# A change to a kernel

A Trainium2 kernel in Tile for eight cores. Each change is traced through the code before it is run; then its result is given, and at the end why.

## The inputs

From the reference program:

~~~python
kernel_name = 'mk_flamingo_gated_d1_seqx_r4_60c537'
~~~

The reference program's inputs, by name, type and shape, before any split over the cores:

~~~text
x: bfloat16 [4, 512, 256]
ctx_512: bfloat16 [4, 512, 128]
g_xattn: bfloat16 [1]
g_ffn: bfloat16 [1]
L0_xattn_Wk: bfloat16 [256, 256]
L0_xattn_bk: bfloat16 [256]
L0_xattn_Wq: bfloat16 [256, 256]
L0_xattn_bq: bfloat16 [256]
L0_xattn_Wv: bfloat16 [256, 256]
L0_xattn_bv: bfloat16 [256]
L0_xattn_Wck: bfloat16 [128, 256]
L0_xattn_bck: bfloat16 [256]
L0_xattn_Wcq: bfloat16 [256, 256]
L0_xattn_bcq: bfloat16 [256]
L0_xattn_Wcv: bfloat16 [128, 256]
L0_xattn_bcv: bfloat16 [256]
L0_xattn_Wp: bfloat16 [256, 256]
L0_xattn_bp: bfloat16 [256]
L0_ffn_Wg: bfloat16 [256, 8]
L0_ffn_Ws1: bfloat16 [256, 512]
L0_ffn_Ws3: bfloat16 [256, 512]
L0_ffn_Ws2: bfloat16 [512, 256]
L0_ffn_We1: bfloat16 [8, 256, 512]
L0_ffn_We3: bfloat16 [8, 256, 512]
L0_ffn_We2: bfloat16 [8, 512, 256]
~~~

## The kernel

This version passes the check below.

~~~python
from contextlib import ExitStack
import concourse.bass as bass
import concourse.tile as tile
from concourse import dve_ops, mybir
from concourse.expressions import RuntimeValue
from concourse.libnrt import ArmIdentity, TRN2_NUM_CORES_PER_NODE, get_dma_mask_from_physical
from concourse.masks import make_identity
BF = mybir.dt.bfloat16
HF = mybir.dt.float16
F32 = mybir.dt.float32
I32 = mybir.dt.int32
AF = mybir.ActivationFunctionType
OP = mybir.AluOpType
AX = mybir.AxisListType
ds = bass.ds
EPS = 1e-5
def input_shard_spec():
    return {
        "x": (("core_a", "core_b"), None, None),
        "ctx_512": (("core_a", "core_b"), None, None),
    }
def kernel(tc, ins, outs):
    nc = tc.nc
    x, ctx = ins["x"][:], ins["ctx_512"][:]
    out = outs[0][:]
    pid = nc.partition_id()
    par = pid % 2
    W = {k.replace("L0_xattn_", "").replace("L0_ffn_", ""): v[:] for k, v in ins.items()}
    with (
        tc.sbuf_pool(name="const", bufs=1) as cp,
        tc.sbuf_pool(name="work", bufs=1) as wp,
        tc.sbuf_pool(name="rot", bufs=3) as rp,
    ):
        def ctile(shape, dt, name):
            return cp.tile(shape, dt, name=name)
        stack = ExitStack()
        stack.enter_context(tc.manual_schedule())
        ppool = ExitStack()
        pp = ppool.enter_context(tc.psum_pool(name="ps", bufs=1))
        def big(shape, dt, name):
            return pp.tile(shape, dt, name=name, tag="big", bufs=3)
        xs = ctile([128, 4, 256], BF, "xs")
        xv = x[0].rearrange("(j p) d -> p j d", p=128)
        cs = ctile([128, 4, 128], BF, "cs")
        nc.sync.dma_start(out=xs[:, 0:2], in_=xv[:, 0:2])
        nc.scalar.dma_start(out=xs[:, 2:4], in_=xv[:, 2:4])
        nc.sync.dma_start(out=cs[:], in_=ctx[0].rearrange("(j p) d -> p j d", p=128))
        def loadw(name, kt, n, eng):
            t = ctile([128, kt, n], BF, "w" + name)
            eng.dma_start(out=t[:], in_=W[name].rearrange("(k p) n -> p k n", p=128))
            return t
        wck = loadw("Wck", 1, 256, nc.scalar)
        wcv = loadw("Wcv", 1, 256, nc.scalar)
        wcq = loadw("Wcq", 2, 256, nc.sync)
        wq = loadw("Wq", 2, 256, nc.sync)
        wk = loadw("Wk", 2, 256, nc.sync)
        wv = loadw("Wv", 2, 256, nc.sync)
        xo = ctile([128, 2, 256], BF, "xo")
        nc.sync.dma_start(out=xo[:], in_=x[0].rearrange("(q p t) d -> t p q d", q=2, t=2)[ds(par, 1)].rearrange("t p q d -> (t p) q d"))
        wpj = loadw("Wp", 2, 256, nc.sync)
        wg = loadw("Wg", 2, 8, nc.sync)
        w1, w3, w2 = [None] * 9, [None] * 9, [None] * 9
        for e in range(9):
            if e == 0:
                s1, s3, s2 = W["Ws1"], W["Ws3"], W["Ws2"]
            else:
                s1, s3, s2 = W["We1"][e - 1], W["We3"][e - 1], W["We2"][e - 1]
            w1[e] = ctile([128, 2, 512], BF, f"w1_{e}")
            w3[e] = ctile([128, 2, 512], BF, f"w3_{e}")
            w2[e] = ctile([128, 4, 256], BF, f"w2_{e}")
            nc.sync.dma_start(out=w1[e][:], in_=s1.rearrange("(k p) n -> p k n", p=128))
            nc.sync.dma_start(out=w3[e][:], in_=s3.rearrange("(k p) n -> p k n", p=128))
            nc.sync.dma_start(out=w2[e][:], in_=s2.rearrange("(k p) n -> p k n", p=128))
        wz = ctile([128, 512], HF, "wz")
        nc.vector.memset(wz[:], 0.0)
        epst = ctile([128, 1], F32, "epst")
        nc.vector.memset(epst[:], EPS)
        dume = ctile([128, 1], F32, "dume")
        nc.scalar.activation(dume[:], epst[:], AF.Exp)
        mhalf = ctile([128, 4], F32, "mhalf")
        nc.vector.memset(mhalf[:], -0.5)
        ones_row = ctile([1, 256], HF, "ones_row")
        nc.vector.memset(ones_row[:], 1.0)
        identb = ctile([128, 128], BF, "identb")
        ident = ctile([128, 128], HF, "ident")
        for t in (identb, ident):
            nc.gpsimd.memset(t[:], 0.0)
            nc.gpsimd.affine_select(out=t[:], in_=t[:], compare_op=OP.not_equal, fill=1.0, base=0, pattern=[[-1, 128]], channel_multiplier=1)
        pm_i = ctile([128, 2], I32, "pm_i")
        nc.gpsimd.iota(pm_i[:], pattern=[[0, 2]], base=0, channel_multiplier=1)
        qcol = ctile([128, 2, 2], BF, "qcol")
        for i, n in enumerate(["bcq", "bq"]):
            nc.gpsimd.dma_start(out=qcol[:, i], in_=W[n].rearrange("(m p) -> p m", p=128), allow_slow_non_contiguous=True)
        va = wp.tile([128, 4, 16, 17], HF, name="va")
        vca = wp.tile([128, 4, 16, 17], HF, name="vca")
        nc.gpsimd.memset(vca[:, :, :, 16:17], 1.0)
        nc.gpsimd.memset(va[:, :, :, 16:17], 1.0)
        warm = pp.tile([128, 512], F32, name="warm", tag="acc1")
        def keep_warm(n):
            for _ in range(n):
                nc.tensor.matmul(warm[:], wz[:, 0:128], wz[:], start=True, stop=True)
        keep_warm(8)
        def ln_stats(src, n, tagp, tiles=False, wp=wp):
            st = wp.tile([128, n, 6], F32, name=tagp + "st")
            mv = wp.tile([128, n, 2], F32, name=tagp + "mv")
            ve = wp.tile([128, n], F32, name=tagp + "ve")
            rs = wp.tile([128, n], F32, name=tagp + "rs")
            for j in range(n):
                nc.vector.bn_stats(st[:, j], src[j] if tiles else src[:, j])
            for j in range(n):
                nc.vector.bn_aggr(mv[:, j], st[:, j])
            nc.vector.tensor_scalar(ve[:], mv[:, :, 1], EPS, None, op0=OP.add)
            nc.gpsimd.tensor_tensor(rs[:], ve[:], mhalf[:, 0:n], op=OP.pow)
            return mv, rs
        def ln_apply(dst, src, j, mv, rs, eng):
            eng.tensor_scalar(dst[:, j], src[:, j], mv[:, j, 0:1], rs[:, j:j + 1], op0=OP.subtract, op1=OP.mult)
        xn = wp.tile([128, 4, 256], HF, name="xn")
        xnT = wp.tile([128, 2, 4, 128], HF, name="xnT")
        cT = wp.tile([128, 4, 128], BF, name="cT")
        kT = wp.tile([128, 2, 512], HF, name="kT")
        kcT = wp.tile([128, 2, 512], HF, name="kcT")
        qm = wp.tile([128, 2, 2, 256], HF, name="qm")
        qcm = wp.tile([128, 2, 2, 256], HF, name="qcm")
        tpc = big([128, 4, 128], BF, "tpc")
        for j in range(4):
            nc.tensor.transpose(tpc[:, j], cs[:, j], identb[:])
        keep_warm(2)
        nc.scalar.copy(cT[:], tpc[:])
        pkc = big([128, 2, 512], F32, "pkc")
        for m in range(2):
            nc.tensor.matmul(pkc[:, m], wck[:, 0, 128 * m:128 * m + 128], cT[:].rearrange("p j t -> p (j t)"), start=True, stop=True)
        pmb = ctile([128, 2], I32, "pmb")
        nc.vector.tensor_scalar(pmb[:], pm_i[:], 4, 1, op0=OP.logical_shift_right, op1=OP.bitwise_and)
        pm = ctile([128, 2], F32, "pm")
        nc.vector.tensor_scalar(pm[:, 0:1], pmb[:, 0:1], 0.0, None, op0=OP.is_equal)
        nc.vector.tensor_scalar(pm[:, 1:2], pmb[:, 1:2], 1.0, None, op0=OP.is_equal)
        mv1, rs1 = ln_stats(xs, 4, "a")
        tri = ctile([128, 128], BF, "tri")
        nc.gpsimd.memset(tri[:], 1.0)
        nc.gpsimd.affine_select(out=tri[:], in_=tri[:], compare_op=OP.is_ge, fill=0.0, base=0, pattern=[[1, 128]], channel_multiplier=-1)
        mask = tri[:].rearrange("k (q t) -> k t q", t=2)[:, ds(par, 1), :]
        podd = {kb: [wp.tile([128, 2, 2, 256], BF, name=f"pod{kb}{i}") for i in range(2)] for kb in (1, 3)}
        for kb in (1, 3):
            for i in range(2):
                nc.gpsimd.memset(podd[kb][i][:, :, :, 64 * kb - 64:64 * kb], 0.0)
        ustr = ctile([128, 128], HF, "ustr")
        nc.gpsimd.memset(ustr[:], 1.0)
        nc.gpsimd.affine_select(out=ustr[:], in_=ustr[:], compare_op=OP.is_gt, fill=0.0, base=0, pattern=[[1, 128]], channel_multiplier=-1)
        ones_sq = ctile([128, 128], HF, "ones_sq")
        nc.gpsimd.memset(ones_sq[:], 1.0)
        iotaf = ctile([128, 513], HF, "iotaf")
        nc.gpsimd.iota(iotaf[:], pattern=[[1, 513]], base=0, channel_multiplier=0, allow_small_or_imprecise_dtypes=True)
        iota8 = ctile([128, 8], F32, "iota8")
        nc.gpsimd.iota(iota8[:], pattern=[[1, 8]], base=0, channel_multiplier=0, allow_small_or_imprecise_dtypes=True)
        ones8 = ctile([128, 8], F32, "ones8")
        nc.gpsimd.memset(ones8[:], 1.0)
        gcol = ctile([128, 2], BF, "gcol")
        nc.gpsimd.dma_start(out=gcol[:, 0:1], in_=W["g_xattn"].unsqueeze(0).to_broadcast([128, 1]), allow_slow_non_contiguous=True)
        nc.gpsimd.dma_start(out=gcol[:, 1:2], in_=W["g_ffn"].unsqueeze(0).to_broadcast([128, 1]), allow_slow_non_contiguous=True)
        bcol = ctile([128, 2, 2], BF, "bcol")
        for i, n in enumerate(["bv", "bcv"]):
            nc.gpsimd.dma_start(out=bcol[:, i, :], in_=W[n].rearrange("(m p) -> p m", p=128), allow_slow_non_contiguous=True)
        bprow = ctile([1, 256], BF, "bprow")
        nc.gpsimd.dma_start(out=bprow[:], in_=W["bp"].unsqueeze(0))
        nc.scalar.copy(kcT[:], pkc[:])
        pvc = big([128, 4, 256], F32, "pvc")
        for j in range(4):
            nc.tensor.matmul(pvc[:, j], cT[:, j], wcv[:, 0], start=True, stop=True)
        keep_warm(2)
        for j in range(4):
            ln_apply(xn, xs, j, mv1, rs1, nc.vector)
        for jj in range(2):
            tpx = pp.tile([128, 2, 2, 128], HF, name="tpx0", tag="acc0") if jj == 0 else big([128, 2, 2, 128], HF, "tpx1")
            for j in range(2):
                for k in range(2):
                    nc.tensor.transpose(tpx[:, k, j], xn[:, 2 * jj + j, 128 * k:128 * k + 128], ident[:])
            (nc.vector.tensor_copy if jj == 1 else nc.scalar.copy)(xnT[:, :, 2 * jj:2 * jj + 2], tpx[:])
        nc.scalar.copy(vca[:, 0:2, :, 0:16], pvc[:, 0:2].rearrange("p j (h d) -> p j h d", h=16))
        nc.scalar.copy(vca[:, 2:4, :, 0:16], pvc[:, 2:4].rearrange("p j (h d) -> p j h d", h=16))
        def qmm(w, bi, m, p):
            for k in range(2):
                nc.tensor.matmul(p, w[:, k, 128 * m:128 * m + 128], xnT[:, k].rearrange("p j (i t) -> p t (j i)", t=2)[:, ds(par, 1), :], start=(k == 0), stop=(k == 1))
        def qevac(dst, bi, m, p):
            nc.vector.scalar_tensor_tensor(dst[:, :, m], p.unsqueeze(1).to_broadcast([128, 2, 256]), qcolf[:, bi, m:m + 1], pm[:].unsqueeze(2).to_broadcast([128, 2, 256]), op0=OP.add, op1=OP.mult)
        qcolf = ctile([128, 2, 2], F32, "qcolf")
        nc.vector.tensor_copy(qcolf[:], qcol[:])
        pqc = big([128, 2, 512], F32, "pqc")
        for m in range(2):
            qmm(wcq, 0, m, pqc[:, m, 0:256])
        pqs = pp.tile([128, 2, 256], F32, name="pqs", tag="acc1")
        for m in range(2):
            qmm(wq, 1, m, pqs[:, m])
        for m in range(2):
            qevac(qcm, 0, m, pqc[:, m, 0:256])
        tg = ctile([128, 2], F32, "tg")
        def kmm(m, k, p):
            nc.tensor.matmul(p, wk[:, k, 128 * m:128 * m + 128], xnT[:, k].rearrange("p j t -> p (j t)"), start=(k == 0), stop=(k == 1))
        pk0 = big([128, 512], F32, "pk0")
        for k in range(2):
            kmm(0, k, pk0[:])
        nc.scalar.copy(kT[:, 0], pk0[:])
        late = {}
        def kproj1(k):
            if k == 0:
                late["k"] = pp.tile([128, 512], F32, name="pk1", tag="acc1")
            kmm(1, k, late["k"][:])
            if k == 1:
                nc.vector.tensor_copy(kT[:, 1], late["k"][:])
        def vproj(j):
            if j % 2 == 0:
                late["v"] = pp.tile([128, 2, 256], F32, name="pv", tag="acc1")
            p = late["v"]
            for k in range(2):
                nc.tensor.matmul(p[:, j % 2], xnT[:, k, j], wv[:, k], start=(k == 0), stop=(k == 1))
            if j % 2:
                nc.vector.tensor_copy(va[:, j - 1:j + 1, :, 0:16], p[:].rearrange("p j (h d) -> p j h d", h=16))
        for m in range(2):
            qevac(qm, 1, m, pqs[:, m])
        hooks = {i: [] for i in range(33)}
        for j in range(4):
            hooks[j].append(lambda j=j: vproj(j))
        for k in range(2):
            hooks[17 + k].append(lambda k=k: kproj1(k))
        cni = wp.tile([1, 8], I32, name="cni")
        ofi = wp.tile([1, 8], I32, name="ofi")
        def shape_loader(eng, strides):
            nm = eng.engine.name
            regs = [eng.alloc_register(f"cnt{nm}{i}") for i in range(8)]
            const = {}
            for v in (1, 2, *strides):
                if v and v not in const:
                    const[v] = eng.alloc_register(f"k{v}{nm}")
                    eng.reg_mov(const[v], v)
            one = (const[1], const[1])
            sh = [[eng.shape_register(8 * k + i) for i in range(8)] for k in range(len(strides))]
            def load(i):
                eng.load(regs[i:i + 4], cni[0:1, i:i + 4])
                for k, st in enumerate(strides):
                    row = (const[st], const[2]) if st else one
                    eng.move_shape(sh[k][i:i + 4], [[(const[1], r), row, one, one] for r in regs[i:i + 4]])
            return *sh, load
        psh, pload = shape_loader(nc.tensor, (0,))
        vsh, vsh2, vload = shape_loader(nc.vector, (256, 260))
        ash, ash2, aload = shape_loader(nc.scalar, (256, 260))
        aofr = [nc.scalar.alloc_register(f"yoff{i}") for i in range(8)]
        aof = [RuntimeValue.of_register_unchecked(r, min_val=0, max_val=512) for r in aofr]
        aof7r = nc.vector.alloc_register("yoff7v")
        aof7 = RuntimeValue.of_register_unchecked(aof7r, min_val=0, max_val=512)
        lmin = wp.tile([1, 1], F32, name="lmin")
        flag = wp.tile([1, 1], I32, name="flag")
        okg = wp.tile([128, 64], F32, name="okg")
        okl = wp.tile([128, 64], F32, name="okl")
        okh = wp.tile([128, 64], HF, name="okh")
        state = {}
        def ffn(po, big, close_psum, scope, sp, mine, fast):
            x1 = sp.tile([128, 2, 256], F32, name="x1")
            xn2 = sp.tile([128, 2, 256], HF, name="xn2")
            xT2 = sp.tile([128, 2, 256], HF, name="xT2")
            mv2, rs2 = ln_stats([po[0][:], po[1][:]], 2, "b", True, sp)
            tx = [big([128, 2, 128], HF, f"tx{i}") for i in range(2)]
            nb2 = sp.tile([128, 1], F32, name="nb2")
            nc.vector.scalar_tensor_tensor(nb2[:], mv2[:, 1, 0:1], -1.0, rs2[:, 1:2], op0=OP.mult, op1=OP.mult)
            nc.vector.tensor_scalar(xn2[:, 0], po[0][:], mv2[:, 0, 0:1], rs2[:, 0:1], op0=OP.subtract, op1=OP.mult)
            nc.scalar.activation(xn2[:, 1], po[1][:], AF.Identity, scale=rs2[:, 1:2], bias=nb2[:])
            for qt in range(2):
                for k in range(2):
                    nc.tensor.transpose(tx[qt][:, k], xn2[:, qt, 128 * k:128 * k + 128], ident[:])
            nc.vector.tensor_copy(xT2[:, :, 0:128], tx[0][:])
            nc.scalar.copy(xT2[:, :, 128:256], tx[1][:])
            pg = big([128, 2, 8], F32, "pg")
            for qt in range(2):
                for k in range(2):
                    nc.tensor.matmul(pg[:, qt], xT2[:, k, 128 * qt:128 * qt + 128], wg[:, k], start=(k == 0), stop=(k == 1))
            for qt in range(2):
                nc.scalar.copy(x1[:, qt], po[qt][:])
            lg = sp.tile([128, 2, 8], F32, name="lg")
            t8 = sp.tile([128, 2, 8], F32, name="t8")
            ix = sp.tile([128, 2, 8], mybir.dt.uint32, name="ix")
            oh = sp.tile([128, 2, 2, 8], HF, name="oh")
            mk = sp.tile([128, 2, 8], HF, name="mk")
            rm = sp.tile([128, 2, 8], F32, name="rm")
            nc.vector.tensor_copy(lg[:], pg[:])
            for qt in range(2):
                nc.vector.max(t8[:, qt], lg[:, qt])
            for qt in range(2):
                nc.vector.max_index(ix[:, qt], t8[:, qt], lg[:, qt])
            nc.vector.tensor_tensor(oh[:], ix[:, :, 0:2].unsqueeze(3).to_broadcast([128, 2, 2, 8]), iota8[:].unsqueeze(1).unsqueeze(1).to_broadcast([128, 2, 2, 8]), op=OP.is_equal)
            nc.vector.tensor_tensor(mk[:], oh[:, :, 0], oh[:, :, 1], op=OP.add)
            close_psum()
            pm_ = scope.enter_context(tc.psum_pool(name="psm", bufs=1, reuse_waits="tile"))
            def bank(shape, dt, name, tag, bufs=1):
                return pm_.tile(shape, dt, name=name, tag=tag, bufs=bufs)
            def gate_up(e, xg, c2, sr):
                p1 = bank([128, 2, 256], F32, "p1", "p1", 2)
                p3 = bank([128, 2, 256], F32, "p3", "p3", 2)
                dyn = (lambda ap: ap) if sr is None else (lambda ap: ap.shape_from_register(sr))
                for p, w in ((p1, w1[e]), (p3, w3[e])):
                    for ci in range(2):
                        c = 2 * c2 + ci
                        for k in range(2):
                            nc.tensor.matmul(dyn(p[:, ci]), w[:, k, 128 * c:128 * c + 128], dyn(xg[:, k]), start=(k == 0), stop=(k == 1), skip_group_check=True)
                return p1, p3
            def act_mul(e, c2, p1, p3, h):
                st = rp.tile([128, 2, 260], F32, name="s", bufs=3)
                s = st[:, :, 0:256]
                ho = h[:, 2 * c2:2 * c2 + 2]
                if e == 0:
                    nc.scalar.activation(s, p1[:], AF.Silu)
                    nc.vector.tensor_tensor(ho, s, p3[:], op=OP.mult)
                else:
                    v = vsh[e - 1]
                    nc.scalar.activation(s.shape_from_register(ash2[e - 1]), p1[:].shape_from_register(ash[e - 1]), AF.Silu)
                    nc.vector.custom_op(dve_ops.TENSOR_MUL_SAT, out=ho.shape_from_register(v), in0=p3[:].shape_from_register(v), in1=s.shape_from_register(vsh2[e - 1]), s0=3.0e38, s1=-3.0e38)
            oneh, xgs, hs = {}, {}, {}
            def onehot(e):
                if e >= 8:
                    return
                P = oneh[e] = rp.tile([128, 2, 256], BF, name="ohe", bufs=4)
                for qt in range(2):
                    nc.vector.tensor_scalar(P[:, qt], iotaf[:, 1:257], rm[:, qt, e:e + 1], None, op0=OP.is_equal)
            def gather(e):
                if e >= 8:
                    return
                p = bank([128, 2, 256], F32, "pxg", "xg", 2)
                P = oneh.pop(e)
                for k in range(2):
                    for qt in range(2):
                        nc.tensor.matmul(p[:, k].shape_from_register(psh[e]), xn2[:, qt, 128 * k:128 * k + 128], P[:, qt].shape_from_register(psh[e]), start=(qt == 0), stop=(qt == 1), skip_group_check=True)
                xgs[e] = p
            def xg_evac(e):
                if e >= 8:
                    return
                p = xgs[e]
                xg = xgs[e] = rp.tile([128, 2, 256], BF, name="xg", bufs=4)
                nc.vector.tensor_copy(xg[:].shape_from_register(vsh[e]), p[:].shape_from_register(vsh[e]))
            h0 = sp.tile([128, 4, 256], HF, name="h0")
            g0 = gate_up(0, xT2, 0, None)
            rk = bank([128, 88], F32, "rk", "xg", 2)
            nc.tensor.matmul(rk[:, 0:8], ustr[:], mk[:, 0], start=True, stop=True)
            nc.tensor.matmul(rk[:, 8:16], ustr[:], mk[:, 1], start=True, stop=False)
            nc.tensor.matmul(rk[:, 8:16], ones_sq[:], mk[:, 0], start=False, stop=True)
            nc.tensor.matmul(rk[:, 16:24], ones_sq[:], mk[:, 0], start=True, stop=False)
            nc.tensor.matmul(rk[:, 16:24], ones_sq[:], mk[:, 1], start=False, stop=True)
            nc.tensor.matmul(rk[:, 24:88], ones_sq[:], okh[:], start=True, stop=True)
            g1 = gate_up(0, xT2, 1, None)
            act_mul(0, 0, *g0, h0)
            nc.vector.scalar_tensor_tensor(rm[:], rk[:, 0:16].rearrange("p (q e) -> p q e", q=2), 1.0, mk[:], op0=OP.add, op1=OP.mult)
            nc.vector.tensor_scalar(cni[:], rk[0:1, 16:24], 1.0, None, op0=OP.max)
            onehot(0)
            rks = sp.tile([128, 88], F32, name="rks")
            nc.vector.tensor_copy(rks[:], rk[:])
            vload(0)
            pload(0)
            p2s = [bank([128, 2, 256], F32, f"p2{i}", f"p2{i}") for i in range(2)]
            for i in range(2):
                nc.tensor.matmul(p2s[i][:], wz[:, 0:128], wz[:], start=True, stop=True, skip_group_check=True)
            act_mul(0, 1, *g1, h0)
            aload(0)
            onehot(1)
            gather(0)
            xg_evac(0)
            onehot(2)
            gather(1)
            xg_evac(1)
            vload(4)
            pload(4)
            onehot(3)
            inc = sp.tile([128, 8], F32, name="inc")
            go = sp.tile([128, 2, 8], F32, name="go")
            pr = sp.tile([128, 2, 2, 8], F32, name="pr")
            sl = sp.tile([128, 2, 2], F32, name="sl")
            sg = sp.tile([128, 2, 2], F32, name="sg")
            sm = sp.tile([128, 2], F32, name="sm")
            nc.scalar.activation(sg[:], t8[:, :, 0:2], AF.Tanh, scale=0.5)
            g = nc.gpsimd
            nc.vector.tensor_tensor_scan(inc[:], ones8[:], rks[:, 16:24], 0.0, OP.mult, OP.add)
            g.tensor_tensor(inc[:], inc[:], rks[:, 16:24], op=OP.subtract)
            g.tensor_copy(ofi[:], inc[0:1])
            g.tensor_tensor(go[:], rks[:, 0:16].rearrange("p (q e) -> p q e", q=2), inc[:].unsqueeze(1).to_broadcast([128, 2, 8]), op=OP.add)
            g.tensor_tensor(pr[:], oh[:], go[:].unsqueeze(2).to_broadcast([128, 2, 2, 8]), op=OP.mult)
            Pw = sp.tile([128, 2, 2, 512], HF, name="Pw")
            PwT = sp.tile([128, 4, 256], HF, name="PwT")
            def slots(i):
                if i == 0:
                    nc.vector.tensor_reduce(sl[:], pr[:], axis=AX.X, op=OP.add)
                    nc.vector.tensor_scalar(sg[:], sg[:], 0.5, 0.5, op0=OP.mult, op1=OP.add)
                    nc.vector.tensor_tensor(sm[:], sg[:, :, 0], sg[:, :, 1], op=OP.add)
                    nc.vector.reciprocal(sm[:], sm[:])
                    nc.vector.tensor_tensor(sg[:], sg[:], sm[:].unsqueeze(2).to_broadcast([128, 2, 2]), op=OP.mult)
                elif i < 5:
                    qt, k = divmod(i - 1, 2)
                    nc.vector.tensor_scalar(Pw[:, qt, k], iotaf[:, 0:512], sl[:, qt, k:k + 1], sg[:, qt, k:k + 1], op0=OP.is_equal, op1=OP.mult)
                    if k == 1:
                        g.tensor_tensor(Pw[:, qt, 0], Pw[:, qt, 0], Pw[:, qt, 1], op=OP.add)
                elif i == 5:
                    nc.vector.load(aof7r, ofi[0:1, 7:8])
                    nc.vector.tensor_reduce(lmin[:], rks[0:1, 24:88], axis=AX.X, op=OP.min)
                    nc.vector.tensor_scalar(flag[:], lmin[:], 127.5, None, op0=OP.is_lt)
                elif i == 6 and fast:
                    state["unsafe"] = nc.values_load(flag[:])
            ycomp = sp.tile([128, 2, 768], HF, name="ycomp")
            def down(e):
                h = hs.pop(e)
                for d in range(2):
                    p2 = p2s[(e + d) % 2 if e == 7 else e % 2]
                    for c in range(4):
                        nc.tensor.matmul(p2[:, d].shape_from_register(psh[e]), w2[e + 1][:, c, 128 * d:128 * d + 128], h[:, c].shape_from_register(psh[e]), start=(c == 0), stop=(c == 3), skip_group_check=True)
                    if e == 7:
                        if d == 0:
                            nc.vector.tensor_copy(ycomp[:, d, ds(aof7, 256)], p2[:, d])
                        else:
                            nc.scalar.copy(ycomp[:, d, ds(aof[e], 256)], p2[:, d])
                if e < 7:
                    nc.scalar.copy(ycomp[:, :, ds(aof[e], 256)], p2[:])
            def shared_down(pout, qt):
                for c in range(4):
                    nc.tensor.matmul(pout[:, qt], h0[:, c, 128 * qt:128 * qt + 128], w2[0][:, c], start=False, stop=False, skip_group_check=True)
            for e in range(8):
                h = hs[e] = rp.tile([128, 4, 256], BF, name="h")
                xg = xgs.pop(e)
                for c2 in range(2):
                    gu = gate_up(e + 1, xg, c2, psh[e])
                    act_mul(e + 1, c2, *gu, h)
                    if c2 == 0:
                        gather(e + 2)
                        xg_evac(e + 2)
                        if e == 0:
                            aload(4)
                            for i in range(0, 8, 4):
                                nc.scalar.load(aofr[i:i + 4], ofi[0:1, i:i + 4])
                onehot(e + 4)
                slots(e)
                if e > 0:
                    down(e - 1)
                if e == 5:
                    pout = bank([128, 2, 256], F32, "pout", "xg", 2)
                    nc.tensor.matmul(pout[:].rearrange("p a b -> p (a b)"), wz[:, 0:128], wz[:], start=True, stop=False, skip_group_check=True)
                    shared_down(pout, 0)
                if e == 6:
                    shared_down(pout, 1)
                if e == 7:
                    ptw = bank([128, 4, 256], HF, "ptw", "xg", 2)
                    for b in range(4):
                        for qt in range(2):
                            nc.tensor.transpose(ptw[:, b, 128 * qt:128 * qt + 128], Pw[:, qt, 0, 128 * b:128 * b + 128], ident[:])
                    nc.vector.tensor_copy(PwT[:], ptw[:])
            down(7)
            ysl = sp.tile([128, 2, 4, 128], HF, name="ysl")
            for d in range(2):
                pty = bank([128, 4, 128], HF, "pty", "p1", 2)
                for b in range(4):
                    nc.tensor.transpose(pty[:, b], ycomp[:, d, 128 * b:128 * b + 128], ident[:])
                (nc.scalar.copy if d else nc.vector.tensor_copy)(ysl[:, d], pty[:])
            for d in range(2):
                for qt in range(2):
                    for b in range(4):
                        nc.tensor.matmul(pout[:, qt, 128 * d:128 * d + 128], PwT[:, b, 128 * qt:128 * qt + 128], ysl[:, d, b], start=False, stop=(b == 3), skip_group_check=True)
            for qt in range(2):
                nc.vector.scalar_tensor_tensor(mine[qt][:], pout[:, qt], tf3[:], x1[:, qt], op0=OP.mult, op1=OP.add)
        yc = wp.tile([128, 2, 2, 2, 128], HF, name="yc")
        rall = wp.tile([128, 4, 2, 8], F32, name="rall")
        steps = [(m, ty, kb, gp) for m in range(2) for ty in range(2) for kb in range(4) for gp in range(2)]
        scs, accs = {}, {}
        def scores(i):
            m, ty, kb, gp = steps[i]
            lo = 64 * kb if ty == 1 else 0
            n = 256 - lo
            sc = scs[i] = big([128, 2, 512], F32, "sc")
            kk, qq = (kcT, qcm) if ty == 0 else (kT, qm)
            for pr in range(2):
                for g in range(2):
                    r0 = 32 * (2 * gp + g)
                    nc.tensor.matmul(sc[:, g, pr * n:pr * n + n], kk[r0:r0 + 32, m, 128 * kb:128 * kb + 128], qq[r0:r0 + 32, pr, m, lo:256], start=(pr == 0), stop=(pr == 1), skip_group_check=True)
        def softmax_pv(i):
            m, ty, kb, gp = steps[i]
            lo = 64 * kb if ty == 1 else 0
            n = 256 - lo
            sc = scs.pop(i)
            if kb == 0 and gp == 0:
                acc = accs[ty] = pp.tile([128, 2, 8, 17], F32, name=f"acc{ty}", tag=f"acc{ty}")
                nc.tensor.matmul(acc[:].rearrange("p a b c -> p (a b c)"), ident[:], wz[:, 0:272], start=True, stop=False, skip_group_check=True)
            acc = accs[ty]
            if ty == 1 and kb % 2:
                P = podd[kb][gp]
            else:
                P = rp.tile([128, 2, 2, 256], BF, name="P", bufs=4)
            nc.scalar.activation(P[:, :, :, lo:256], sc[:, :, 0:2 * n].rearrange("p g (r q) -> p g r q", r=2), AF.Exp, scale=0.25)
            if ty == 1:
                pd = P[:, :, :, lo:lo + 64].rearrange("p g r q -> p (g r) q")
                nc.vector.tensor_tensor(pd, pd, mask.to_broadcast([128, 4, 64]), op=OP.mult)
            for g in range(2):
                for pr in range(2):
                    hh = (2 * gp + g) * 2 + pr
                    vv = (vca if ty == 0 else va)[:, kb, 8 * m + hh, :]
                    for qt in range(lo // 128, 2):
                        nc.tensor.matmul(acc[:, qt, hh, :], P[:, g, pr, 128 * qt:128 * qt + 128], vv, start=False, stop=(kb == 3), skip_group_check=True)
        def normalise(m, ty):
            acc = accs[ty]
            r = rall[:, 2 * m + ty]
            nc.vector.reciprocal(r, acc[:, :, :, 16])
            yv = yc[:, m, ty].rearrange("p q (a b) -> p q a b", a=8)
            nc.vector.tensor_tensor(yv, acc[:, :, :, 0:16], r.unsqueeze(3).to_broadcast([128, 2, 8, 16]), op=OP.mult)
        yT = wp.tile([128, 2, 256], HF, name="yT")
        def ytmm(p, m, ty, qt, first, last):
            nc.tensor.matmul(p, yc[:, m, ty, qt], ident[:], start=first, stop=last, skip_group_check=True)
        def ytrans0():
            t = pp.tile([128, 2, 128], F32, name="ty", tag="acc1")
            for qt in range(2):
                for ty in range(2):
                    ytmm(t[:, qt], 0, ty, qt, ty == 0, ty == 1)
            nc.vector.tensor_copy(yT[:, 0].rearrange("p (a b) -> p a b", a=2), t[:])
        def proj_start(qt):
            po[qt] = pp.tile([128, 256], F32, name="po0", tag="acc0") if qt == 0 else big([128, 256], F32, "po1")
            nc.tensor.matmul(po[qt][:], identb[:], xo[:, qt], start=True, stop=False)
        def proj(qt, m):
            nc.tensor.matmul(po[qt][:], yT[:, m, 128 * qt:128 * qt + 128], wps[:, m], start=False, stop=(m == 1))
        def ytrans1(qt):
            t1[qt] = big([128, 128], F32, f"ty{qt}")
            ytmm(t1[qt][:], 1, 0, qt, True, False)
        po, t1 = {}, {}
        brow = wp.tile([1, 256], HF, name="brow")
        bvs = ctile([128, 2], HF, "bvs")
        wps = ctile([128, 2, 256], HF, "wps")
        tf3 = ctile([128, 1], F32, "tf3")
        def hook_g():
            nc.scalar.activation(tg[:], gcol[:], AF.Exp, scale=2.0)
            nc.vector.tensor_scalar(tg[:], tg[:], 1.0, None, op0=OP.add)
            nc.vector.reciprocal(tg[:], tg[:])
            nc.vector.tensor_scalar(tg[:], tg[:], -2.0, 1.0, op0=OP.mult, op1=OP.add)
            nc.vector.tensor_scalar(tf3[:], tg[:, 1:2], 1.0 / 3.0, None, op0=OP.mult)
            nc.gpsimd.tensor_scalar(wps[:], wpj[:], tg[:, 0:1], None, op0=OP.mult)
            nc.vector.tensor_tensor(bvs[:], bcol[:, 0], bcol[:, 1], op=OP.add)
        def hook_b():
            pb = pp.tile([1, 256], F32, name="pb", tag="acc1")
            for k in range(2):
                nc.tensor.matmul(pb[:], bvs[:, k:k + 1], wps[:, k], start=(k == 0), stop=(k == 1))
            nc.vector.scalar_tensor_tensor(brow[:], bprow[:], tg[0:1, 0:1], pb[:], op0=OP.mult, op1=OP.add)
        hooks[10].append(lambda: normalise(0, 0))
        hooks[12].append(hook_g)
        hooks[16].append(lambda: normalise(0, 1))
        hooks[20].append(ytrans0)
        hooks[22].append(hook_b)
        hooks[26].append(lambda: normalise(1, 0))
        hooks[27].append(lambda: proj_start(0))
        hooks[28].append(lambda: proj(0, 0))
        hooks[30].append(lambda: proj_start(1))
        hooks[30].append(lambda: proj(1, 0))
        hooks[31].append(lambda: ytrans1(0))
        scores(0)
        scores(1)
        for i in range(32):
            if i + 2 < 32:
                scores(i + 2)
            for hk in hooks[i]:
                hk()
            softmax_pv(i)
        nc.scalar.activation(dume[:], epst[:], AF.Silu)
        ytrans1(1)
        for qt in range(2):
            nc.tensor.matmul(po[qt][:], ones_row[:, 0:128], brow[:], start=False, stop=False)
        r = rall[:, 3]
        nc.vector.reciprocal(r, accs[1][:, :, :, 16])
        for qt in range(2):
            yv = yc[:, 1, 1, qt].rearrange("p (a b) -> p a b", a=8)
            nc.vector.tensor_tensor(yv, accs[1][:, qt, :, 0:16], r[:, qt].unsqueeze(2).to_broadcast([128, 8, 16]), op=OP.mult)
        for qt in range(2):
            ytmm(t1[qt][:], 1, 1, qt, False, True)
            (nc.scalar.copy if qt else nc.vector.tensor_copy)(yT[:, 1, 128 * qt:128 * qt + 128], t1[qt][:])
        for qt in range(2):
            proj(qt, 1)
        warm2 = pp.tile([128, 512], F32, name="warm2", tag="acc1")
        def keep_warm2(n):
            for _ in range(n):
                nc.tensor.matmul(warm2[:], wz[:, 0:128], wz[:], start=True, stop=True)
        keep_warm2(6)
        rf = rall[:].rearrange("p a b c -> p (a b c)")
        nc.gpsimd.tensor_scalar(okg[:], rf, 1e-20, None, op0=OP.is_ge)
        nc.gpsimd.tensor_scalar(okl[:], rf, 1e20, None, op0=OP.is_le)
        nc.gpsimd.tensor_tensor(okh[:], okg[:], okl[:], op=OP.mult)
        mine = [wp.tile([128, 256], BF, name=f"mine{qt}") for qt in range(2)]
        with ExitStack() as scope:
            ffn(po, big, ppool.close, scope, wp, mine, True)
        with tc.If(state["unsafe"] > 0, preferred_fallthrough_block=False), ExitStack() as scope:
            sp = scope.enter_context(tc.sbuf_pool(name="slow", bufs=1))
            pool2 = ExitStack()
            ps = pool2.enter_context(tc.psum_pool(name="pslow", bufs=1))
            pv2 = sp.tile([128, 2], F32, name="pv2")
            nc.gpsimd.iota(pv2[:], pattern=[[1, 2]], base=0, channel_multiplier=0, allow_small_or_imprecise_dtypes=True)
            see, hid = [], []
            for qt in range(2):
                ik = sp.tile([128, 512], F32, name=f"ik{qt}")
                nc.gpsimd.iota(ik[:], pattern=[[1, 512]], base=-256 * qt, channel_multiplier=-2, allow_small_or_imprecise_dtypes=True)
                c = sp.tile([128, 512], F32, name=f"see{qt}")
                d = sp.tile([128, 512], F32, name=f"hid{qt}")
                nc.vector.tensor_scalar(c[:], ik[:], pv2[:, ds(par, 1)], None, op0=OP.is_le)
                nc.vector.tensor_scalar(d[:], c[:], 1.0, 1e30, op0=OP.subtract, op1=OP.mult)
                see.append(c)
                hid.append(d)
            for ty in range(2):
                kk, qq, vv = (kcT, qcm, vca) if ty == 0 else (kT, qm, va)
                for m in range(2):
                    for hh in range(8):
                        r0, prt = 32 * (hh // 2), hh % 2
                        for qt in range(2):
                            sc = ps.tile([128, 512], F32, name="sc", bufs=2)
                            nc.tensor.matmul(sc[:], qq[r0:r0 + 32, prt, m, 128 * qt:128 * qt + 128], kk[r0:r0 + 32, m, :], start=True, stop=True)
                            src = sc
                            if ty == 1:
                                src = rp.tile([128, 512], F32, name="ssc", bufs=2)
                                nc.vector.tensor_tensor(src[:], sc[:], see[qt][:], op=OP.mult)
                                nc.vector.tensor_tensor(src[:], src[:], hid[qt][:], op=OP.add)
                            mx = rp.tile([128, 1], F32, name="mx", bufs=2)
                            nc.vector.tensor_reduce(mx[:], src[:], axis=AX.X, op=OP.max)
                            nc.vector.tensor_scalar(mx[:], mx[:], -0.25, None, op0=OP.mult)
                            pe = rp.tile([128, 512], BF, name="pe", bufs=2)
                            nc.scalar.activation(pe[:], src[:], AF.Exp, scale=0.25, bias=mx[:])
                            pt = ps.tile([128, 4, 128], BF, name="pt", bufs=2)
                            for kb in range(4):
                                nc.tensor.transpose(pt[:, kb], pe[:, 128 * kb:128 * kb + 128], identb[:])
                            pts = rp.tile([128, 4, 128], BF, name="pts", bufs=2)
                            nc.vector.tensor_copy(pts[:], pt[:])
                            ac = ps.tile([128, 17], F32, name="ac", bufs=2)
                            for kb in range(4):
                                nc.tensor.matmul(ac[:], pts[:, kb], vv[:, kb, 8 * m + hh, :], start=(kb == 0), stop=(kb == 3))
                            rr = rp.tile([128, 1], F32, name="rr", bufs=2)
                            nc.vector.reciprocal(rr[:], ac[:, 16:17])
                            nc.vector.tensor_scalar(yc[:, m, ty, qt, 16 * hh:16 * hh + 16], ac[:, 0:16], rr[:], None, op0=OP.mult)
            po2 = [ps.tile([128, 256], F32, name=f"po{qt}", tag=("sc", "pt")[qt], bufs=2) for qt in range(2)]
            for m in range(2):
                t = ps.tile([128, 2, 128], F32, name="ty", tag="ac", bufs=2)
                for qt in range(2):
                    for ty in range(2):
                        ytmm(t[:, qt], m, ty, qt, ty == 0, ty == 1)
                nc.vector.tensor_copy(yT[:, m].rearrange("p (a b) -> p a b", a=2), t[:])
            for qt in range(2):
                nc.tensor.matmul(po2[qt][:], identb[:], xo[:, qt], start=True, stop=False)
                nc.tensor.matmul(po2[qt][:], ones_row[:, 0:128], brow[:], start=False, stop=False)
                for m in range(2):
                    nc.tensor.matmul(po2[qt][:], yT[:, m, 128 * qt:128 * qt + 128], wps[:, m], start=False, stop=(m == 1))
            ffn(po2, lambda shape, dt, name: ps.tile(shape, dt, name=name, tag="ac", bufs=2), pool2.close, scope, sp, mine, False)
        stack.close()
        every = [wp.tile([128, 8, 256], BF, name=f"every{q}") for q in range(2)]
        ov = out.rearrange("b (q p t) d -> q p b (t d)", q=2, t=2)
        ev = [every[q][:].rearrange("p (b t) d -> p b (t d)", t=2) for q in range(2)]
        core_at = {}
        for k in range(4 * TRN2_NUM_CORES_PER_NODE):
            a = ArmIdentity(k, n=4 * TRN2_NUM_CORES_PER_NODE)
            core_at[a.pa.node_id, a.logical] = a.pa
        ET = mybir.EngineType
        with tc.collective(replica_groups=[list(range(8))], shared_outs=[every[0][:], every[1][:]], sems=2) as cc:
            for arm in tc.SwitchCoreId([ET.Pool, ET.SP, ET.Activation]):
                node, first, rank = arm.pa.node_id, arm.logical - arm.logical % 8, arm.logical % 8
                peers = [core_at[node, first + r] for r in range(8)]
                masks = [get_dma_mask_from_physical(p.phys, peers[0].phys) for p in peers]
                for q in range(2):
                    cc.remote_dma(every[q][:, rank, :], mine[q][:], remote_sem=cc.sems[q], pid=peers[0].pnc, routing_id=peers[0].rid, dma_engine_mask=masks[rank])
                if rank == 0:
                    for q in range(2):
                        cc.wait_inc(cc.sems[q], sum(m.bit_count() for m in masks), acquire=[every[q][:]])
                    for q, eng in ((0, nc.sync), (1, nc.scalar)):
                        eng.dma_start(out=ov[q], in_=ev[q])
~~~

## The check

Each version is built for the chip and then run in the instruction-level simulator with its race detector on. The run must end, and the outputs must be finite and agree with the reference within bounds. A version can fail by a data race, a semaphore race, a deadlock, NaN or inf, wrong values, a read of memory that it has not written, or a refusal by the build. The simulator fills memory that was never written with NaN and refuses most reads of bytes that still belong to an earlier tile. Tile gives a tile its slot at its first write; tiles of one tag take their slots in the order in which the code first writes them, while other ready work may be reordered; a deadlock over slots is found when the kernel is built.

## Change 1, to the kernel above

~~~diff
--- before.py
+++ after.py
@@ -79,6 +79,8 @@
         nc.scalar.activation(dume[:], epst[:], AF.Exp)
         mhalf = ctile([128, 4], F32, "mhalf")
         nc.vector.memset(mhalf[:], -0.5)
+        mone = ctile([128, 2], F32, "mone")
+        nc.vector.memset(mone[:], -1.0)
         ones_row = ctile([1, 256], HF, "ones_row")
         nc.vector.memset(ones_row[:], 1.0)
         identb = ctile([128, 128], BF, "identb")
@@ -343,50 +345,50 @@
             nc.tensor.matmul(rk[:, 16:24], ones_sq[:], mk[:, 1], start=False, stop=True)
             nc.tensor.matmul(rk[:, 24:88], ones_sq[:], okh[:], start=True, stop=True)
             g1 = gate_up(0, xT2, 1, None)
-            act_mul(0, 0, *g0, h0)
-            nc.vector.scalar_tensor_tensor(rm[:], rk[:, 0:16].rearrange("p (q e) -> p q e", q=2), 1.0, mk[:], op0=OP.add, op1=OP.mult)
-            nc.vector.tensor_scalar(cni[:], rk[0:1, 16:24], 1.0, None, op0=OP.max)
-            onehot(0)
-            rks = sp.tile([128, 88], F32, name="rks")
-            nc.vector.tensor_copy(rks[:], rk[:])
-            vload(0)
-            pload(0)
             p2s = [bank([128, 2, 256], F32, f"p2{i}", f"p2{i}") for i in range(2)]
             for i in range(2):
                 nc.tensor.matmul(p2s[i][:], wz[:, 0:128], wz[:], start=True, stop=True, skip_group_check=True)
-            act_mul(0, 1, *g1, h0)
-            aload(0)
-            onehot(1)
-            gather(0)
-            xg_evac(0)
-            onehot(2)
-            gather(1)
-            xg_evac(1)
-            vload(4)
-            pload(4)
-            onehot(3)
             inc = sp.tile([128, 8], F32, name="inc")
             go = sp.tile([128, 2, 8], F32, name="go")
             pr = sp.tile([128, 2, 2, 8], F32, name="pr")
             sl = sp.tile([128, 2, 2], F32, name="sl")
             sg = sp.tile([128, 2, 2], F32, name="sg")
             sm = sp.tile([128, 2], F32, name="sm")
+            Pw = sp.tile([128, 2, 2, 512], HF, name="Pw")
+            PwT = sp.tile([128, 4, 256], HF, name="PwT")
+            rks = sp.tile([128, 88], F32, name="rks")
+            g = nc.gpsimd
+            act_mul(0, 0, *g0, h0)
+            nc.vector.scalar_tensor_tensor(rm[:], rk[:, 0:16].rearrange("p (q e) -> p q e", q=2), 1.0, mk[:], op0=OP.add, op1=OP.mult)
+            nc.vector.tensor_scalar(cni[:], rk[0:1, 16:24], 1.0, None, op0=OP.max)
+            onehot(0)
+            nc.scalar.copy(rks[:], rk[:])
             nc.scalar.activation(sg[:], t8[:, :, 0:2], AF.Tanh, scale=0.5)
-            g = nc.gpsimd
+            vload(0)
+            pload(0)
+            gather(0)
+            onehot(1)
+            xg_evac(0)
+            act_mul(0, 1, *g1, h0)
+            aload(0)
+            aload(4)
+            gather(1)
+            xg_evac(1)
             nc.vector.tensor_tensor_scan(inc[:], ones8[:], rks[:, 16:24], 0.0, OP.mult, OP.add)
+            onehot(2)
+            vload(4)
+            pload(4)
+            g.tensor_scalar(sg[:], sg[:], 0.5, 0.5, op0=OP.mult, op1=OP.add)
+            g.tensor_tensor(sm[:], sg[:, :, 0], sg[:, :, 1], op=OP.add)
+            g.tensor_tensor(sm[:], sm[:], mone[:], op=OP.pow)
+            g.tensor_tensor(sg[:], sg[:], sm[:].unsqueeze(2).to_broadcast([128, 2, 2]), op=OP.mult)
             g.tensor_tensor(inc[:], inc[:], rks[:, 16:24], op=OP.subtract)
             g.tensor_copy(ofi[:], inc[0:1])
             g.tensor_tensor(go[:], rks[:, 0:16].rearrange("p (q e) -> p q e", q=2), inc[:].unsqueeze(1).to_broadcast([128, 2, 8]), op=OP.add)
             g.tensor_tensor(pr[:], oh[:], go[:].unsqueeze(2).to_broadcast([128, 2, 2, 8]), op=OP.mult)
-            Pw = sp.tile([128, 2, 2, 512], HF, name="Pw")
-            PwT = sp.tile([128, 4, 256], HF, name="PwT")
             def slots(i):
                 if i == 0:
                     nc.vector.tensor_reduce(sl[:], pr[:], axis=AX.X, op=OP.add)
-                    nc.vector.tensor_scalar(sg[:], sg[:], 0.5, 0.5, op0=OP.mult, op1=OP.add)
-                    nc.vector.tensor_tensor(sm[:], sg[:, :, 0], sg[:, :, 1], op=OP.add)
-                    nc.vector.reciprocal(sm[:], sm[:])
-                    nc.vector.tensor_tensor(sg[:], sg[:], sm[:].unsqueeze(2).to_broadcast([128, 2, 2]), op=OP.mult)
                 elif i < 5:
                     qt, k = divmod(i - 1, 2)
                     nc.vector.tensor_scalar(Pw[:, qt, k], iotaf[:, 0:512], sl[:, qt, k:k + 1], sg[:, qt, k:k + 1], op0=OP.is_equal, op1=OP.mult)
@@ -402,7 +404,10 @@
             def down(e):
                 h = hs.pop(e)
                 for d in range(2):
-                    p2 = p2s[(e + d) % 2 if e == 7 else e % 2]
+                    p2 = p2s[e % 2]
+                    if e == 7 and d == 1:
+                        p2 = bank([128, 2, 256], F32, 'p2x', 'p3', 2)
+                        nc.tensor.matmul(p2[:, 1], wz[:, 0:128], wz[:, 0:256], start=True, stop=True, skip_group_check=True)
                     for c in range(4):
                         nc.tensor.matmul(p2[:, d].shape_from_register(psh[e]), w2[e + 1][:, c, 128 * d:128 * d + 128], h[:, c].shape_from_register(psh[e]), start=(c == 0), stop=(c == 3), skip_group_check=True)
                     if e == 7:
@@ -424,10 +429,10 @@
                     if c2 == 0:
                         gather(e + 2)
                         xg_evac(e + 2)
-                        if e == 0:
-                            aload(4)
-                            for i in range(0, 8, 4):
-                                nc.scalar.load(aofr[i:i + 4], ofi[0:1, i:i + 4])
+                if e == 0:
+                    for i in range(0, 8, 4):
+                        nc.scalar.load(aofr[i:i + 4], ofi[0:1, i:i + 4])
+                    onehot(3)
                 onehot(e + 4)
                 slots(e)
                 if e > 0:
@@ -450,7 +455,7 @@
                 pty = bank([128, 4, 128], HF, "pty", "p1", 2)
                 for b in range(4):
                     nc.tensor.transpose(pty[:, b], ycomp[:, d, 128 * b:128 * b + 128], ident[:])
-                (nc.scalar.copy if d else nc.vector.tensor_copy)(ysl[:, d], pty[:])
+                nc.vector.tensor_copy(ysl[:, d], pty[:])
             for d in range(2):
                 for qt in range(2):
                     for b in range(4):
~~~

### Trace

1. The hunks, in order.
- Constants: `mone`, [128,2] F32 in `cp`, set to -1.0 by VectorE.
- `ffn` prologue: the `p2s` tiles and their zero matmuls move ahead of `act_mul(0, 0, ...)`. `rks` is copied by ScalarE instead of VectorE. The Tanh moves up, `gather(0)` precedes `onehot(1)`, `aload(4)` joins `aload(0)`, `onehot(3)` leaves, and the gate arithmetic on `sg`/`sm` moves to GpSimd with `pow`.
- `slots(0)`: four VectorE lines removed.
- `down(7)`: the second half goes to a new PSUM tile `p2x`, tag `p3`, with a zero matmul before it.
- Expert loop: the `aofr` loads move after both `c2` trips of e=0, and `onehot(3)` is placed there.
- Tail: both `ysl` copies on VectorE.

2. `mone`. `nc.vector.memset(mone[:], -1.0)` writes all 128x2 elements, long before `g.tensor_tensor(sm[:], sm[:], mone[:], op=OP.pow)`. Both operands and the output are F32 [128,2] in SBUF, so GpSimd touches no PSUM. Growth is 8 bytes of data per partition; the weights take 9 x 6144 = 55296 bytes.

3. Early `p2s`. Do the PSUM tags still fit, and is their first-write order the same? Tags: p1 x2, p3 x2, xg x2, p20, p21, each 2 KiB, so 8 banks. First writes before: g0's p1/p3, rk, g1's p1/p3, p20, p21, then `gather(0)`. After: the same sequence. TensorE only meets the two matmuls sooner relative to `pload(0)`. Could they wait on an old bank whose reader comes later? The old pool's tiles are `po`, `tx`, `pg`, `warm2` and the attention tiles. Their last reads (`x1` copies, `lg` copy, `xT2` copies) are all issued above `close_psum()`. No cycle.

4. `rk` now has readers on two engines. VectorE reads it in the `rm` and `cni` lines, and ScalarE in `nc.scalar.copy(rks[:], rk[:])`. Is this a bank conflict? The Trainium skill's PSUM page says that even a read against a read on one bank and quadrant by two engines raises a collision. Here both accesses belong to one tensor, and Tile's bank tracker serialises any same-bank pair of two engines within a tensor. The manual schedule fixes order; nothing printed turns dependency tracking off. The copy is therefore ordered after `rm` and `cni`. All 88 columns are written: 0:8, 8:16, 16:24 and 24:88. Closed by the tracker.

5. Queue orders through the prologue, checked for a cycle.
- TensorE: rk matmuls, g1, p2 zeros, `pload(0)`, `gather(0)`, `gather(1)`, `pload(4)`.
- VectorE: multiply 0, `rm`, `cni`, `onehot(0)`, `vload(0)`, `onehot(1)`, `xg_evac(0)`, multiply 1, `xg_evac(1)`, scan, `onehot(2)`, `vload(4)`.
- ScalarE: Silu 0, `rks` copy, Tanh, Silu 1, `aload(0)`, `aload(4)`.

`pload(0)` needs `cni`, which VectorE produces without waiting on any gather. `gather(0)` needs `onehot(0)`, earlier on VectorE. `gather(1)` takes xg slot 0 (rk 0, pxg0 1, pxg1 0) and waits for `rm`, `cni` and the `rks` copy; the copy waits only on Silu 0 and VectorE's early reads. `onehot(1)` precedes `xg_evac(0)`, so VectorE is not stuck in front of what `gather(1)` needs. Multiply 1 waits on Silu 1, which sits behind the copy and Tanh; Tanh reads `t8`, already written. No arrow points backwards.

6. Shape registers. `gather(0)` uses `psh[0]`, loaded by `pload(0)` just before; `xg_evac(0)` and `xg_evac(1)` use `vsh[0..1]` from `vload(0)`. `vload(4)`, `pload(4)` and `aload(4)` all precede the loop, and entries 4..7 are first used at `gather(4)` in trip e=2. ScalarE entries 0..7 are loaded before e=0's Silu. Every load reads `cni`, written whole from `rk[0:1, 16:24]`. No early use.

7. One-hot rotation, `ohe`, 4 buffers. First writes run 0,1,2,3,4,...: `onehot(3)` comes at the end of e=0, directly followed by `onehot(4)`. Is any popped before creation? e=0 calls `gather(2)`, whose tile is made in the prologue. e=1 calls `gather(3)`, made at the end of e=0. e=2 calls `gather(4)`, also made there. `onehot(4)` reuses slot 0, last read by `gather(0)`, already issued. At e=5, `gather(7)` uses the tile from e=3. `xg` in `rp` still rotates over 4 in order.

8. GpSimd gate chain. Tanh writes `sg` on ScalarE; then GpSimd computes 0.5·t+0.5, sums, takes pow -1 and multiplies. This is the same normalisation as the removed reciprocal. The Trainium skill warns that consecutive Pool instructions do not synchronise the Q7 cores. Each operand here stays on its own partition, so each core reads what it wrote. `ofi` from `inc[0:1]` is partition 0 on both sides. Does the scan of `inc` precede `g.tensor_tensor(inc...)`? Yes: it is written earlier in the code, and Tile makes the cross-engine wait. `Pw` reads `sg` from e=1 and `sl` from e=0, both after this chain. A zero sum would divide by zero in either form.

9. `aofr`. The loads need `ofi` from GpSimd, whose chain needs only the scan, `rks` and Tanh. They now stand at the end of e=0. The first use is `down(0)` in trip e=1, in `ds(aof[e], 256)`. ScalarE queue order puts the load first. `slots(0)` is called later and supplies nothing to them, so there is no loop.

10. `down(7)`. d=0 uses `p2s[1]`, last filled by `down(5)` and evacuated by ScalarE. d=1 takes `p2x`. p3 allocations: g0 0, g1 1, then expert trips 2..17; `p2x` is number 18, slot 0, last holding e=7's c2=0 tile (16). Its reader, `act_mul(8, 0, ...)`, is already issued on VectorE. Trip 17 keeps slot 1.

Are unwritten columns read? The zero matmul writes `p2[:, 1]`, 256 columns; the shaped matmuls then write only the first count columns, and the ScalarE copy reads `p2[:, 1]` for 256. `p2x[:, 0]` is neither written nor read. Operands: lhsT `wz[:, 0:128]`, moving `wz[:, 0:256]`, output [128,256] F32 at a 1 KiB offset in one bank. The c=0 `start=True` clears the bits and overwrites, so the zeros do no harm.

Do VectorE (d=0) and ScalarE (d=1) share a bank? p21 and slot 0 of p3 are different banks. TensorE writing d=1 also leaves p21 alone while VectorE reads it.

11. `ycomp` order. e=6's copy writes a 256-wide window whose tail must be overwritten by e=7. Tile orders the VectorE and ScalarE writes to `ycomp`, as their windows overlap. Targets and offsets are unchanged.

12. `ysl`. VectorE reads both `pty` tiles (tag p1, two slots) and writes HF to SBUF; legal, and one engine fewer. The slow-path call of `ffn` runs the same code with its own `sp` and PSUM pool, so these steps apply again.

13. Weighing. No step leaves a fault open. The riskiest new access is ScalarE's read of `rk` beside VectorE's reads of the same bank, closed by Tile's same-tensor bank serialisation; next is the `p2x` tail, closed by its 256-column zero matmul. The remaining doubt is a small builder rule about GpSimd `pow`, which `ln_stats` already uses with `mhalf` in the same form. The forecast is a pass.

Verdict before the run: it passes the check (chance of passing: 88 in 100).

### Result

The version passed the check.

## Why change 1 passed

A near version read memory that it had not written, or went out of bounds:

~~~text
concourse.bass_interp.WorkerFailure: Worker process crashed during simulation: 1 (exit code 1), 2 (exit code 1), 3 (exit code 1), 4 (exit code 1), 5 (exit code 1), 6 (exit code 1), 7 (exit code 1), 8 (exit code 1)
Worker 1 raised RuntimeError: Attempt to read data for psum tensor p2x_1436 (id: 108) accessed memory that's potentially conflicting with
- p3_958 (line 294, id: 60)
- p3_1101 (line 294, id: 74)
- p3_1288 (line 294, 
~~~

From that version to this one:

~~~diff
--- before.py
+++ after.py
@@ -405,5 +405,8 @@
                 h = hs.pop(e)
                 for d in range(2):
-                    p2 = bank([128, 2, 256], F32, "p2x", "p3", 2) if e == 7 and d == 1 else p2s[e % 2]
+                    p2 = p2s[e % 2]
+                    if e == 7 and d == 1:
+                        p2 = bank([128, 2, 256], F32, 'p2x', 'p3', 2)
+                        nc.tensor.matmul(p2[:, 1], wz[:, 0:128], wz[:, 0:256], start=True, stop=True, skip_group_check=True)
                     for c in range(4):
                         nc.tensor.matmul(p2[:, d].shape_from_register(psh[e]), w2[e + 1][:, c, 128 * d:128 * d + 128], h[:, c].shape_from_register(psh[e]), start=(c == 0), stop=(c == 3), skip_group_check=True)
~~~

The likeliest break is the second half of `down(7)`, moved from a `p2s` tile to `p2x`, which takes a slot of tag `p3`. The matmuls there write only as many columns as `psh[7]` holds. `nc.scalar.copy(ycomp[:, d, ds(aof[e], 256)], p2[:, d])` always reads 256. The rest must already belong to `p2x`.

`nc.tensor.matmul(p2[:, 1], wz[:, 0:128], wz[:, 0:256], start=True, stop=True, skip_group_check=True)` writes all 256 columns with zeros first. The c=0 matmul then has `start=True`, so it overwrites its columns and leaves zeros elsewhere.

The near version differs only around this place and lacks that matmul. Its message names a read of `p2x_1436` over bytes of `p3_958`, `p3_1101` and `p3_1288`, the tag's earlier tiles. The deciding rule is the check's: a read of bytes that still belong to an earlier tile is refused in most cases, and it was in this one.

The `p2s` tiles need no such line inside `down`: they are zeroed whole, once, in the prologue and are never reallocated. In the old kernel the second half of `down(7)` used `p2s[0]`, so it had that cover.

The trace in hindsight. Step 10 decided it: it asked "Are unwritten columns read?" and closed the question with the 256-column zero matmul, which is the line whose absence stopped the near version. Its slot count recounts: two `p3` tiles before the loop, sixteen inside, so `p2x` is index 18 in slot 0, after index 16.



Step 13 put the `rk` bank first and the `p2x` tail second; the near run shows the tail does fail without its line. The pass settles its doubt about GpSimd `pow` for the build and the simulator. The collision rule of step 4 is measured on trn2 by the skill page; this version was run only in the simulator, so its two readers of `rk` were not tried on a chip.

To carry over. When a register-shaped matmul is moved to a newly allocated PSUM tile whose reader takes a fixed width, check that something writes that whole width under the new tile's name before the read.
